# A change to a kernel

A Trainium2 kernel in raw Bass. Each change is traced through the code before it is run; then its result is given, and at the end why.

## The inputs

From the reference program:

~~~python
kernel_name = 'mk_flamingo_gated_d2_seqx_r4_4d8f2a'
~~~

The reference program's inputs, by name, type and shape:

~~~text
x: float32 [8, 256, 256]
ctx_1024: float32 [8, 256, 256]
g_xattn: float32 [2]
g_ffn: float32 [2]
L0_xattn_Wq: float32 [256, 256]
L0_xattn_bq: float32 [256]
L0_xattn_Wk: float32 [256, 256]
L0_xattn_bk: float32 [256]
L0_xattn_Wv: float32 [256, 256]
L0_xattn_bv: float32 [256]
L0_xattn_Wo: float32 [256, 256]
L0_xattn_bo: float32 [256]
L0_ffn_slot_init: float32 [64, 256]
L0_ffn_slot_scale: float32 [64, 1]
L0_ffn_w1: float32 [128, 512]
L0_ffn_b1: float32 [128]
L0_ffn_w2: float32 [64, 128]
L0_ffn_b2: float32 [64]
L0_ffn_gru_wih: float32 [768, 256]
L0_ffn_gru_whh: float32 [768, 256]
L0_ffn_gru_bih: float32 [768]
L0_ffn_gru_bhh: float32 [768]
L0_ffn_wv: float32 [256, 256]
L0_ffn_bv: float32 [256]
L0_ffn_wo: float32 [256, 256]
L0_ffn_bo: float32 [256]
L0_ffn_tau: float32 [1]
L1_xattn_gamma_media: float32 [256]
L1_xattn_beta_media: float32 [256]
L1_xattn_gamma_lat: float32 [256]
L1_xattn_beta_lat: float32 [256]
L1_xattn_Wq: float32 [256, 1024]
L1_xattn_bq: float32 [1024]
L1_xattn_Wkv: float32 [256, 2048]
L1_xattn_bkv: float32 [2048]
L1_xattn_Wo: float32 [1024, 256]
L1_xattn_bo: float32 [256]
L1_ffn_clip_x: float32 [1]
L1_ffn_clip_down: float32 [1]
L1_ffn_w_gate: float32 [704, 256]
L1_ffn_w_up: float32 [704, 256]
L1_ffn_w_down: float32 [256, 704]
~~~

## The kernel

This version passes the check below. Parts that the changes do not touch are left out, as marked.

~~~python
from contextlib import ExitStack
import numpy as np
import concourse.bass as bass
import concourse.mybir as mybir
ALU = mybir.AluOpType
ACT = mybir.ActivationFunctionType
AX_X = mybir.AxisListType.X
F32 = mybir.dt.float32
F32R = mybir.dt.float32r
BF16 = mybir.dt.bfloat16
I8 = mybir.dt.int8
P = 128
B, T, D = 8, 256, 256
NT = B * T // P
TT = T // P
DC = D // P
# ... lines 17 to 19 left out
HP = 2
# ... lines 21 to 23 left out
NS, HID = 64, 128
TOPK = 8
NPAIR = B // 2
# ... lines 27 to 31 left out
INNER = H1 * DH
KEYS = 2 * T
KT = KEYS // P
# ... lines 35 to 38 left out
CH = 512
QMAX = 127.0
def wait(eng, sem, count):
    if isinstance(count, int) and count <= 0:
        return
    eng.wait_ge(sem, count)
# ... lines 45 to 48 left out
def flat(ap):
    return ap.rearrange("p a d -> p (a d)")
def tiles(x_sb, n):
    return flat(x_sb[:, bass.ds(n * TT, TT), :])
# ... lines 53 to 63 stand in the diff
        w_hi, w_lo = (part(1, 1536 * i, 1536).rearrange("p (a c n) -> p a c n", a=3, c=DC) for i in range(2))
        wo = sb("a_wo", [P, DC, D])
        bkq = sb("a_bkq", [P, 2, DC])
        bv_col = sb("a_bv_col", [P, DC])
        bv_wide = sb("a_bv_wide", [P, DC, P])
        bo = sb("a_bo", [P, D])
        minus_half4 = sb("a_minus_half", [P, 4])
        minus_half = minus_half4[:, 0:TT]
        ctx_in = slot["ctx"].rearrange("p (t d) -> p t d", t=TT)
        stats = sb("a_stats", [P, TT, 6])
        moments = sb("a_moments", [P, TT, 2])
        var_eps = sb("a_var_eps", [P, TT])
        rstd = sb("a_rstd", [P, TT])
        xn = slot["woT"].rearrange("p (t d) -> p t d", t=TT)
# ... lines 78 to 80 left out
        k_stack = (shared[2][:, :, :, :].rearrange("p a c n -> p (a c n)").rearrange("p (r t) -> p r t", r=NR), sb("a_k_stack", [P, NR, T], F32R)[:, :, :])
        q_stack = sb("a_q_stack", [P, 2, NR, T], F32R)
        v_ones = sb("a_v_ones", [P, 2, TT, H0, VW])
        neg_max = sb("a_neg_max", [P, 2, TT, HP, 2])
        max_parts = sb("a_max_parts", [P, 2, TT, P], F32R)
        shift = part(1, 4352, 512).rearrange("p (a n) -> p a n", a=2)
        probsT = sb("a_probsT", [P, 2, HG, TT, T])
        oT = sb("a_oT", [P, 2, H0 // HG, T])
        r_sum = sb("a_r_sum", [P, TT, H0])
# ... lines 90 to 106 stand in the diff
                   dve_passed pool_passed sp_passed""".split()
        s = {k: sem("a_" + k) for k in names}
        w1, w2, wih, whh, wv_s, wo_s = (gru[k] for k in ("w1", "w2", "wih", "whh", "wv", "wo"))
        N_SMALL = 12
        SLOT_BANKS = (pK, pV)
        TURNS = [(slot["w1T"], [w1[:, c * P:(c + 1) * P] for c in range(2 * DC)])]
        for dst, src, rows in ((slot["wihT"], wih, 6), (whhT, whh, 6), (woT, wo_s, DC)):
# ... lines 114 to 120 left out
        HALF = 2 * 3 * HP * DMA
# ... lines 122 to 139 left out
        def _(sp):
            later = lambda n: not isinstance(n, int) or n > 0
            x_view = a["x"].rearrange("b (t p) d -> p (b t) d", p=P)
            def load_ctx(n):
                if later(n):
                    pause(sp, s["cT"], n, s["sp_passed"])
                sp.dma_start(ctx_in[:, :, :], a["ctx_1024"][bass.ds(n, 1), :, :].rearrange("a (t p) d -> p (a t) d", p=P)).then_inc(s["ctx"], DMA)
# ... lines 147 to 158 left out
            def load_x(n):
                pause(sp, s["stats"], n, s["sp_passed"])
                sp.dma_start(x_sb[:, bass.ds(TT * n, TT), :], a["x"][bass.ds(n, 1), :, :].rearrange("a (t p) d -> p (a t) d", p=P)).then_inc(s["x"], DMA)
# ... lines 162 to 171 left out
            sp.dma_start(x_sb[:, 0:TT, :], x_view[:, 0:TT, :]).then_inc(s["x0"], DMA)
            sp.dma_start(w_raw[:, 1, :, :], a["L0_xattn_Wk"].rearrange("(c p) n -> p c n", p=P)).then_inc(s["load_k"], DMA)
            sp.dma_start(w_raw[:, 0, :, :], a["L0_xattn_Wq"].rearrange("(c p) n -> p c n", p=P)).then_inc(s["load_q"], DMA)
            for i, name in enumerate(("L0_xattn_bk", "L0_xattn_bq")):
                for j in range(DC):
                    sp.dma_start(bkq[:, i, j:j + 1], a[name][j * P:(j + 1) * P].rearrange("(r e d) -> e d r", e=HP, d=DK), allow_slow_non_contiguous=True).then_inc(s["load_b"], DMA)
            load_ctx(1)
            sp.dma_start(x_sb[:, TT:2 * TT, :], x_view[:, TT:2 * TT, :]).then_inc(s["x1"], DMA)
            sp.dma_start(w_raw[:, 2, :, :], a["L0_xattn_Wv"].rearrange("(c p) n -> p c n", p=P)).then_inc(s["load_v"], DMA)
            sp.dma_start(bv_col[:, :], a["L0_xattn_bv"].rearrange("(c p) -> p c", p=P), allow_slow_non_contiguous=True).then_inc(s["load_v"], DMA)
            sp.dma_start(gates[:, 0:2], a["g_xattn"].partition_broadcast(P)).then_inc(s["load_g"], DMA)
            sp.dma_start(gates[:, 2:4], a["g_ffn"].partition_broadcast(P)).then_inc(s["load_g"], DMA)
            first_stacks()
            load_ctx(2)
            sp.dma_start(x_sb[:, 2 * TT:3 * TT, :], x_view[:, 2 * TT:3 * TT, :]).then_inc(s["x2"], DMA)
            stacks(1, 1, False)
            sp.dma_start(bo[:, :], a["L0_xattn_bo"].partition_broadcast(P)).then_inc(s["load_o"], DMA)
            sp.dma_start(wo[:, :, :], a["L0_xattn_Wo"].rearrange("(c p) n -> p c n", p=P)).then_inc(s["load_o"], DMA)
            for name, dst in (("L0_ffn_w1", gru["w1"]), ("L0_ffn_w2", gru["w2"])):
                sp.dma_start(dst[:, :], a[name]).then_inc(s["next"], DMA)
            for i in range(2):
# ... lines 193 to 195 left out
                sp.dma_start(wih[:, bass.ds(3 * i, 3), :], a["L0_ffn_gru_wih"].rearrange("(r p) d -> p r d", p=P)[:, bass.ds(3 * i, 3), :]).then_inc(s["next"], DMA)
# ... lines 197 to 199 left out
                sp.dma_start(whh[:, bass.ds(3 * i, 3), :], a["L0_ffn_gru_whh"].rearrange("(r p) d -> p r d", p=P)[:, bass.ds(3 * i, 3), :]).then_inc(s["next"], DMA)
# ... lines 201 to 241 left out
                nc.gpsimd.tensor_tensor(rstd[:, :], var_eps[:, :], minus_half[:, :], ALU.pow).then_inc(s["rstd"], 1)
# ... lines 243 to 279 left out
                nc.gpsimd.tensor_tensor(slot["rstd"][:, t4], slot["var_eps"][:, t4], minus_half4[:, :], ALU.pow).then_inc(s["slot_rstd"], 1)
# ... lines 281 to 285 left out
        def _(act):
# ... lines 287 to 299 left out
            def high(n, projected, parts, bank, bias, done):
# ... lines 301 to 303 left out
                if isinstance(n, int) and n == 2:
                    act.wait_ge(s["first_k"], 6 * DMA)
                    act.wait_ge(s["first_q"], 2 * DMA)
# ... lines 307 to 313 left out
            def exps(n, G, r):
                wait(act, s["PV"], G - 1)
                for e in range(HP):
                    act.wait_ge(s["ST"], 2 * n + e + 1)
                    nc.scalar.activation(probsT[:, r // 2 % 2, 2 * (r % 2) + e, :, :], pT[:, e, :, :], ACT.Exp).then_inc(s["exp"], 1)
            def shift_out(b, g):
# ... lines 320 to 322 left out
                nc.scalar.copy(shift[:, buf, :], pO[:, 1, :]).then_inc(s["shift"], 1)
# ... lines 324 to 329 left out
            def group_out(b, par, g, turned):
# ... lines 331 to 333 left out
                nc.scalar.copy(oT[:, par, g, :], pO[:, 0, :]).then_inc(s["oT"], 1)
            def onT_out(m):
                act.wait_ge(s["onT"], m + 1)
                nc.scalar.copy(oT_norm[:, :], pP[:, :]).then_inc(s["onT_sb"], 1)
            def weight_out(i):
# ... lines 339 to 343 left out
                nc.scalar.copy(dst, bank[:, 0:len(source) * P]).then_inc(s["wT_act"], 1)
# ... lines 345 to 369 left out
            act.wait_ge(s["load_k"], DMA)
            weights_hi(1, "wk")
            act.wait_ge(s["load_q"], DMA)
            nc.scalar.mul(w_raw[:, 0, :, :], w_raw[:, 0, :, :], DK ** -0.5).then_inc(s["scale"], 1)
            act.wait_ge(s["scale"], 1)
            weights_hi(0, "wq")
            act.wait_ge(s["load_b"], 4 * DMA)
            nc.scalar.mul(bkq[:, 1, :], bkq[:, 1, :], DK ** -0.5).then_inc(s["bias"], 1)
            act.wait_ge(s["bias"], 1)
# ... lines 379 to 381 left out
            act.wait_ge(s["load_v"], 2 * DMA)
            nc.scalar.copy(w_hi[:, 2, :, :], w_raw[:, 2, :, :]).then_inc(s["wv"], 1)
            q_high(0, 0, pV)
            act.wait_ge(s["ones"], 1)
            v_out(0, 0, pO[:, :, :].rearrange("p a t -> p (a t)"))
            xnT_hi(1, flat(pT[:, 1, :, :]))
            k_high(1, 1, pP)
            q_high(1, 1, pK)
            act.wait_ge(s["load_g"], 2 * DMA)
            nc.scalar.activation(gates[:, :], gates[:, :], ACT.Tanh).then_inc(s["gate"], 1)
# ... lines 392 to 395 left out
            weight_out(NTURN - 2)
            weight_out(NTURN - 1)
            for t in range(TT):
# ... lines 399 to 404 stand in the diff
                dve.wait_ge(s[done], 1)
                for c, j in COLUMNS:
                    last = nc.vector.tensor_tensor(by_place(w_lo[:, i, :, :])[:, c, j, :, :, :], by_head(w_raw[:, i, :, :])[:, c, j, :, :, :],
                                                   by_place(w_hi[:, i, :, :])[:, c, j, :, :, :].bitcast(F32), ALU.subtract)
                last.then_inc(s[done], 1)
            def norm_stats(n):
                if isinstance(n, int) and n < 3:
                    dve.wait_ge(s[("x0", "x1", "x2")[n]], DMA)
                else:
                    pause(dve, s["x"], DMA * n - 2 * DMA, s["dve_passed"])
                for t in range(TT):
                    last = nc.vector.bn_stats(stats[:, t, :], x_sb[:, bass.ds(TT * n + t, 1), :].rearrange("p a d -> p (a d)"))
                last.then_inc(s["stats"], 1)
            def norm_moments(n):
                pause(dve, s["stats"], n + 1, s["dve_passed"])
                for t in range(TT):
                    last = nc.vector.bn_aggr(moments[:, t, :], stats[:, t, :])
                last.then_inc(s["moments"], 1)
                dve.wait_ge(s["moments"], n + 1)
                wait(dve, s["rstd"], n)
                nc.vector.tensor_scalar(var_eps[:, :], moments[:, :, 1], EPS, None, ALU.add).then_inc(s["var"], 1)
            def norm_apply(n):
                dve.wait_ge(s["rstd"], n + 1)
                wait(dve, s["xT"], n)
# ... lines 429 to 431 left out
                last.then_inc(s["xn"], 1)
# ... lines 433 to 448 left out
            def pair_max(n, G, r):
                wait(dve, s["parts"], 2 * G - 2)
                for e in range(HP):
                    dve.wait_ge(s["S"], 2 * n + e + 1)
                    nc.vector.tensor_reduce(neg_max[:, r // 2 % 2, :, e, r % 2], pS[:, e, :, :], AX_X, ALU.max, negate=True).then_inc(s["max"], 1)
# ... lines 454 to 460 left out
            def out_bias(m):
                dve.wait_ge(s["wo"], m + 1)
                if isinstance(m, int) and m == 0:
                    dve.wait_ge(s["bo"], 1)
                wait(dve, s["res"], m)
                nc.vector.tensor_tensor(out_b[:, :, :], pP[:, :].rearrange("p (t d) -> p t d", d=D),
                                        bo[:, None, :].broadcast_to([P, TT, D]), ALU.add).then_inc(s["ob"], 1)
            def bias_out():
                dve.wait_ge(s["bvo"], 1)
                nc.vector.tensor_tensor(bo[:, :], pP[:, 0:D], bo[:, :], ALU.add).then_inc(s["bo"], 1)
            def residual(m):
                dve.wait_ge(s["ob"], m + 1)
                nc.vector.scalar_tensor_tensor(out=tiles(x_sb, m), in0=flat(out_b[:, :, :]), scalar=gates[:, 0:1],
                                               in1=tiles(x_sb, m), op0=ALU.mult, op1=ALU.add).then_inc(s["res"], 1)
            def weight_out(i):
                dst, source = TURNS[i]
                dve.wait_ge(s["wT"], i + 1)
                nc.vector.tensor_copy(dst, pV[:, 0:len(source) * P]).then_inc(s["wT_dve"], 1)
# ... lines 479 to 483 left out
            def slot_norm(p):
# ... lines 485 to 489 left out
                nc.vector.tensor_scalar(slot["var_eps"][:, 4 * p:4 * p + 4], slot["moments"][:, 4 * p:4 * p + 4, 1], EPS, None, ALU.add).then_inc(s["slot_var"], 1)
            def slot_apply(p):
                dve.wait_ge(s["slot_rstd"], p + 1)
                for i in range(4 * p, 4 * p + 4):
                    last = nc.vector.tensor_scalar(xn1[:, i, 0:D], x_sb[:, i, :], slot["moments"][:, i, 0:1], slot["rstd"][:, i:i + 1], ALU.subtract, ALU.mult)
                last.then_inc(s["slot_xn"], 1)
# ... lines 496 to 515 left out
                nc.vector.tensor_tensor(out_b[:, t, :], out_bank(t)[:, 0:D], bo[:, :], ALU.add).then_inc(s["ob"], 1)
# ... lines 517 to 590 left out
            nc.vector.tensor_tensor(w_lo[:, 2, :, :], w_raw[:, 2, :, :], w_hi[:, 2, :, :].bitcast(F32), ALU.subtract).then_inc(s["wv"], 1)
# ... lines 592 to 594 left out
            nc.vector.tensor_copy(bv_wide[:, :, :], bv_col[:, :, None].broadcast_to([P, DC, P])).then_inc(s["bvw"], 1)
# ... lines 596 to 610 left out
            nc.vector.scalar_tensor_tensor(out=slot["bias1"], in0=bias_bank, scalar=1.0 / NS, in1=slot["b1"],
                                           op0=ALU.mult, op1=ALU.add).then_inc(s["bias1"], 1)
# ... lines 613 to 616 left out
        def _(pe):
# ... lines 618 to 657 left out
            def scores(b, par, r):
# ... lines 659 to 665 left out
                for e in range(HP):
                    rows = slice(64 * e, 64 * e + 3 * DK)
                    wait(pe, s["max"], 2 * n - HP + e + 1)
# ... lines 669 to 672 left out
            def shifted_scores(b, par, r):
# ... lines 674 to 676 left out
                for e in range(HP):
                    rows = slice(64 * e, 64 * e + 3 * DK + 2)
                    wait(pe, s["exp"], 2 * n - HP + e + 1)
# ... lines 680 to 700 left out
            def fold_bias():
                pe.wait_ge(s["bvw"], 1)
                pe.wait_ge(s["load_o"], 2 * DMA)
                for c in range(DC):
                    last = nc.tensor.matmul(pP[:, 0:D], bv_wide[:, c, :], wo[:, c, :], start=(c == 0), stop=(c == DC - 1))
                last.then_inc(s["bvo"], 1)
            def turn_out(m, par, t):
                if t == 0 and isinstance(m, int) and m == 0:
                    pe.wait_ge(s["bo"], 1)
                if t == 0:
                    pe.wait_ge(s["oT"], 4 * m + 4)
                    wait(pe, s["ob"], m)
# ... lines 713 to 720 left out
            def out_project(m):
                pe.wait_ge(s["onT_sb"], m + 1)
                if isinstance(m, int) and m == 0:
                    pe.wait_ge(s["load_o"], 2 * DMA)
# ... lines 725 to 729 left out
            def weight_turn(i):
                dst, source = TURNS[i]
                if i == 0:
                    pe.wait_ge(s["next"], 8 * DMA)
# ... lines 734 to 744 left out
            def slot_bias():
                pe.wait_ge(s["mean"], 1)
                pe.wait_ge(s["max"], HP * NR * B)
                for c in range(DC):
                    last = nc.tensor.matmul(bias_bank, slot["w1T"][:, (DC + c) * HID:(DC + c + 1) * HID], slot["mean_s"][:, c:c + 1], start=(c == 0), stop=(c == DC - 1))
                last.then_inc(s["c1"], 1)
            def last_turn_out(t):
                if t == 0:
                    pe.wait_ge(s["oT"], 4 * B)
                    pe.wait_ge(s["max"], HP * NR * B)
# ... lines 755 to 761 left out
                last.then_inc(s["onT"], 1)
            def last_out_project(t):
                pe.wait_ge(s["onT_sb"], B + t)
                for c in range(DC):
# ... lines 766 to 771 stand in the diff
                    if r + AHEAD < NR:
                        scores(b, par, r + AHEAD)
                    if r == 0:
                        group(b - 1, 1 - par, 3)
# ... lines 776 to 826 left out
            pe.wait_ge(s["wk"], 2)
# ... lines 828 to 830 left out
            pe.wait_ge(s["wq"], 2)
            project_q(0, pV, (s["cT_lo"], 1))
            pe.wait_ge(s["wv"], 2)
# ... lines 834 to 846 left out
            pe.wait_ge(s["units"], 2 * HP * DMA)
# ... lines 848 to 852 left out
            last_turn_out(1)
            weight_turn(NTURN - 1)
            slot_bias()
            last_turn_norm(0)
# ... lines 857 to 869 stand in the diff
        whhT, woT, wv = (slot[k] for k in ("whhT", "woT", "wv"))
# ... lines 871 to 877 stand in the diff
        hT = sb("b_hT", [P, 2, 512])
        lm = sb("b_lm", [P, NT, 2, NS])
        top = sb("b_top", [P, NT, TOPK])
# ... lines 881 to 885 left out
        alpha = sb("b_alpha", [P, NPAIR, TT, 2, NS])
        wsum = sb("b_wsum", [P, NPAIR])
        r_wsum = sb("b_r_wsum", [P, NPAIR])
# ... lines 889 to 892 left out
        turned = sb("b_turned", [P, NPAIR, 512])
        rz = xT[:, :, :, :].rearrange("p a c n -> p (a c) n")
        gi = hT[:, :, :].rearrange("p a (b n) -> p (a b) n", n=D)
        cand = gi
        kvn = lm[:, 0:NT // 2, :, :].rearrange("p (t b) c n -> p t (b c n)", t=KT)
        kvf = rz
        diff = ex_top[:, :, :].rearrange("p (a b) n -> p a (b n)", a=NPAIR)
# ... lines 900 to 907 stand in the diff
        s = {k: sem("b_" + k) for k in names}
        CHUNKS = [(lo, lo + 512) for lo in range(0, 3 * INNER, 512)]
        block = ctx.enter_context(nc.Block())
        @block.sync
        def _(sp):
            sp.dma_start(raw1[:, :, 0:INNER], a["L1_xattn_Wq"].rearrange("(c p) n -> p c n", p=P)).then_inc(s["raw"], DMA)
            sp.dma_start(raw1[:, :, INNER:2 * INNER], a["L1_xattn_Wkv"][:, 0:INNER].rearrange("(c p) n -> p c n", p=P)).then_inc(s["raw"], DMA)
            for c in range(DC):
                sp.dma_start(raw_v[c], a["L1_xattn_Wkv"][c * P:(c + 1) * P, INNER:2 * INNER]).then_inc(s["raw_v"], DMA)
            sp.dma_start(clips[:, 0:1], a["L1_ffn_clip_x"].partition_broadcast(P)).then_inc(s["load_c"], DMA)
            sp.dma_start(clips[:, 1:2], a["L1_ffn_clip_down"].partition_broadcast(P)).then_inc(s["load_c"], DMA)
            sp.dma_start(ctx_in[:, :, :], a["ctx_1024"][0, :, :].rearrange("(t p) d -> p t d", p=P)).then_inc(s["ctx"], DMA)
            column = dict(allow_slow_non_contiguous=True)
            for dst, name in ((cols["gamma"][:, 0, :], "gamma_media"), (cols["gamma"][:, 1, :], "gamma_lat"), (cols["beta"][:, 0, :], "beta_media"), (cols["beta"][:, 1, :], "beta_lat")):
                sp.dma_start(dst, a["L1_xattn_" + name].rearrange("(c p) -> p c", p=P), **column).then_inc(s["cols"], DMA)
            sp.dma_start(cols["bq"][:, :], a["L1_xattn_bq"].rearrange("(h p) -> p h", p=P), **column).then_inc(s["cols"], DMA)
            sp.dma_start(cols["bk"][:, :], a["L1_xattn_bkv"][0:INNER].rearrange("(h p) -> p h", p=P), **column).then_inc(s["cols"], DMA)
            sp.dma_start(cols["bv"][:, :], a["L1_xattn_bkv"][INNER:2 * INNER].rearrange("(h p) -> p h", p=P), **column).then_inc(s["cols"], DMA)
            sp.wait_ge(s["cols"], 7 * DMA)
# ... lines 927 to 933 stand in the diff
            t4 = slice(NT - 4, NT)
            pool.wait_ge(s["var"], 1)
            nc.gpsimd.tensor_tensor(rstd[:, t4], var_eps[:, t4], minus_half[:, :], ALU.pow).then_inc(s["rstd"], 1)
            for i in range(3):
                pool.wait_ge(s["c_var"], i + 1)
# ... lines 939 to 950 stand in the diff
            def gelu(p):
                act.wait_ge(s["h"], p + 1)
                if p >= 2:
                    act.wait_ge(s["logits"], p - 1)
                nc.scalar.activation(hT[:, p % 2, :], ps[:, 4 + p % 2, :], ACT.Gelu, bias=bias1[:, 0:1]).then_inc(s["hT"], 1)
            def exps(p):
                act.wait_ge(s["negtop"], p + 1)
                for i in range(4 * p, 4 * p + 4):
                    last = nc.scalar.activation(ex[:, i, :, :], lm[:, i, :, :], ACT.Exp, bias=neg_top[:, i:i + 1], scale=tau[:, 3:4])
                last.then_inc(s["ex"], 1)
            def high(i):
                lo, hi = CHUNKS[i]
                if i == 0:
                    act.wait_ge(s["raw"], 2 * DMA)
                if lo >= 2 * INNER:
                    if i == 4:
                        act.wait_ge(s["raw_v"], 2 * DMA)
# ... lines 968 to 970 left out
                elif hi <= INNER:
                    nc.scalar.mul(w1_hi[:, :, lo:hi], raw1[:, :, lo:hi], DH ** -0.5).then_inc(s["raw_hi"], 1)
                else:
                    nc.scalar.copy(w1_hi[:, :, lo:hi], raw1[:, :, lo:hi]).then_inc(s["raw_hi"], 1)
            def turned_out(p):
                act.wait_ge(s["turned"], p + 1)
                nc.scalar.copy(turned[:, p, :], ps[:, 4 + p, :]).then_inc(s["turned_sb"], 1)
# ... lines 978 to 983 left out
            def slots_out(p):
                act.wait_ge(s["snewT"], p + 1)
                nc.scalar.copy(snewT[:, p, :], ps[:, p, 0:D]).then_inc(s["snewT_sb"], 1)
            def values_out():
                act.wait_ge(s["wvo"], 2)
                nc.scalar.copy(wvo, ps[:, 3, :]).then_inc(s["wvo_sb"], 1)
            def val_out(p):
                act.wait_ge(s["val"], p + 1)
                nc.scalar.copy(val[:, p, :], ps[:, p, 0:D]).then_inc(s["val_sb"], 1)
            def kv_affine():
                act.wait_ge(s["kv"], 1)
                act.wait_ge(s["cols"], 7 * DMA)
                act.wait_ge(s["snew"], 2)
                for side in range(2):
                    last = nc.scalar.activation(kvf[:, 0, side * T:(side + 1) * T], ps[:, 0, side * T:(side + 1) * T], ACT.Identity,
                                                bias=cols["beta"][:, side, 0:1], scale=cols["gamma"][:, side, 0:1])
                last.then_inc(s["kvf"], 1)
# ... lines 1001 to 1007 stand in the diff
            gelu(1)
            x_out(3)
            gelu(2)
# ... lines 1011 to 1019 left out
            act.wait_ge(s["load_c"], 2 * DMA)
            nc.scalar.activation(clips[:, :], clips[:, :], ACT.Sigmoid).then_inc(s["clip"], 1)
# ... lines 1022 to 1048 left out
        def _(dve):
            def norm_last():
                for i in range(NT - 4, NT):
                    last = nc.vector.bn_stats(stats[:, i % 4, :], x_sb[:, i, :])
                last.then_inc(s["stats"], 1)
                dve.wait_ge(s["stats"], 1)
                for i in range(NT - 4, NT):
                    last = nc.vector.bn_aggr(moments[:, i, :], stats[:, i % 4, :])
                last.then_inc(s["moments"], 1)
                dve.wait_ge(s["moments"], 1)
                nc.vector.tensor_scalar(var_eps[:, NT - 4:NT], moments[:, NT - 4:NT, 1], EPS, None, ALU.add).then_inc(s["var"], 1)
            def norm_apply(p):
                dve.wait_ge(s["rstd"], 1)
                for i in range(4 * p, 4 * p + 4):
                    last = nc.vector.tensor_scalar(xn1[:, i, 0:D], x_sb[:, i, :], moments[:, i, 0:1], rstd[:, i:i + 1], ALU.subtract, ALU.mult)
                last.then_inc(s["xn"], 1)
# ... lines 1065 to 1094 left out
            def slot_means(p):
                dve.wait_ge(s["slots"], p + 1)
                nc.vector.tensor_scalar(wsum[:, p:p + 1], ps[:, p, D:D + 1], 1e-8, None, ALU.add).then_inc(s["wsum"], 1)
# ... lines 1098 to 1100 left out
                nc.vector.tensor_scalar(gi[:, p, :], ps[:, p, 0:D], r_wsum[:, p:p + 1], None, ALU.mult).then_inc(s["gi"], 1)
            def hidden_sums():
                dve.wait_ge(s["gh"], 3)
                nc.vector.tensor_tensor(gh_rz[:, :], ps[:, 3, :], gh_rz[:, :], ALU.add).then_inc(s["gh_sb"], 1)
# ... lines 1105 to 1123 left out
            def kv_affine():
# ... lines 1125 to 1129 left out
                last.then_inc(s["kvf1"], 1)
            def kv_low(c):
                dve.wait_ge(s["kv_hi"], c + 1)
                nc.vector.tensor_tensor(c_kv[:, 1, c, :], kvf[:, c, :], c_kv[:, 0, c, :].bitcast(F32), ALU.subtract).then_inc(s["kv_lo"], 1)
# ... lines 1134 to 1136 left out
            def gate_input(p):
                dve.wait_ge(s["grz"], p + 1)
                nc.vector.tensor_tensor(rz[:, p, :], ps[:, p, :], gh_rz[:, :], ALU.add).then_inc(s["rz_pre"], 1)
            def candidate(p):
# ... lines 1141 to 1144 left out
                nc.vector.tensor_tensor(cand[:, p, :], ps[:, 4 + p, 0:D], cand[:, p, :], ALU.add).then_inc(s["n3"], 1)
# ... lines 1146 to 1152 left out
            def residual(b):
                dve.wait_ge(s["out"], b + 1)
                bank = 4 + b // 2 if b % 2 == 0 else b // 2
                nc.vector.scalar_tensor_tensor(out=tiles(x_sb, b), in0=ps[:, bank, :], scalar=g_f,
                                               in1=tiles(x_sb, b), op0=ALU.mult, op1=ALU.add).then_inc(s["res"], 1)
            def low(i):
                lo, hi = CHUNKS[i]
                dve.wait_ge(s["raw_hi"], i + 1)
                nc.vector.scalar_tensor_tensor(out=w1_lo[:, :, lo:hi], in0=raw1[:, :, lo:hi], scalar=DH ** -0.5 if hi <= INNER else 1.0,
                                               in1=w1_hi[:, :, lo:hi].bitcast(F32), op0=ALU.mult, op1=ALU.subtract).then_inc(s["raw_lo"], 1)
# ... lines 1163 to 1209 left out
            dve.wait_ge(s["cols"], 7 * DMA)
            nc.vector.tensor_scalar(cols["bq"][:, :], cols["bq"][:, :], DH ** -0.5, None, ALU.mult).then_inc(s["bq"], 1)
# ... lines 1212 to 1214 left out
            residual(7)
            kv_low(1)
        @block.tensor
        def _(pe):
# ... lines 1219 to 1236 stand in the diff
                if p >= 2:
                    pe.wait_ge(s["lg"], p - 1)
                for i in range(4):
                    last = nc.tensor.matmul(ps[:, 6 + p % 2, i * NS:(i + 1) * NS], hT[:, p % 2, i * P:(i + 1) * P], w2T[:, :],
                                            start=True, stop=True)
                last.then_inc(s["logits"], 1)
            def gather(p):
# ... lines 1244 to 1250 stand in the diff
                                                start=(t == 0), stop=(t == TT - 1))
                last.then_inc(s["slots"], 1)
            def turn_alpha(p):
                if p == 0:
                    pe.wait_ge(s["hT"], NPAIR)
                if p == 2:
                    pe.wait_ge(s["lg"], NPAIR)
                for t in range(TT):
                    last = nc.tensor.transpose(ps[:, 4 + p, (DC + t) * P:(DC + t + 1) * P], alpha[:, p, t, :, :].rearrange("p a s -> p (a s)"), ident[:, :])
                last.then_inc(s["turned_a"], 1)
            def turn_gi(p):
                pe.wait_ge(s["gi"], p + 1)
                for c in range(DC):
                    last = nc.tensor.transpose(ps[:, 4 + p, c * P:(c + 1) * P], gi[:, p, c * P:(c + 1) * P], ident[:, :])
# ... lines 1265 to 1295 left out
            def hidden_gates(bank, lo, hi):
                for c in range(DC):
                    last = nc.tensor.matmul(ps[:, bank, 0:hi - lo], hsT[:, c * P:(c + 1) * P], whhT[:, c * G3 + lo:c * G3 + hi], start=(c == 0), stop=(c == DC - 1))
                last.then_inc(s["gh"], 1)
            def value_bias():
                for k in range(DC):
                    last = nc.tensor.matmul(ps[:, 7, D:2 * D], bv_rows[:, k, :], woT[:, k * D:(k + 1) * D], start=(k == 0), stop=(k == DC - 1))
                last.then_inc(s["gh"], 1)
            def fold_values(d):
                if d == 0:
                    pe.wait_ge(s["gi"], NPAIR)
                for k in range(DC):
                    last = nc.tensor.matmul(ps[:, 3, d * D:(d + 1) * D], wv[:, k, d * P:(d + 1) * P], woT[:, k * D:(k + 1) * D], start=(k == 0), stop=(k == DC - 1))
                last.then_inc(s["wvo"], 1)
            def turn_kv(c):
                if c == 0:
                    pe.wait_ge(s["ctxn"], 1)
                    pe.wait_ge(s["latn"], 1)
                    pe.wait_ge(s["res"], 2)
# ... lines 1315 to 1322 stand in the diff
            logits(0)
            turn_x(3)
            hidden(2)
            logits(1)
# ... lines 1327 to 1333 stand in the diff
            gather(1)
            turn_alpha(1)
            turn_gi(0)
            gather(2)
# ... lines 1338 to 1373 left out
def attention1(nc, a, x_sb, ident, g_x, w_hi, w_lo, c_kv, cols, ctx_in, xT3, amax, ident_b, ones_row, ffn_w, ffn_scales, ffn_w8, wT, xscale, clips, down, wo_raw, raw_v):
    ctx, sems = ExitStack(), []
    with ctx:
        sb = lambda name, shape, dt=F32: ctx.enter_context(nc.sbuf_tensor(name, shape, dt))
        pb = lambda name, shape, dt=F32: ctx.enter_context(nc.psum_tensor(name, shape, dt))
        sem = lambda name: sems.append(nc.alloc_semaphore(name)) or sems[-1]
        wo_hi = sb("c_wo_hi", [P, H1, D], F32R)
        warm = sb("c_warm", [P, 1])
        WO_AT = (0, 3, 5, 9)
        wo_lo = sb("c_wo_lo", [P, H1, D], F32R)
        bo = sb("c_bo", [P, D])
        minus_half = sb("c_minus_half", [P, KT])
        stats = sb("c_stats", [P, KT, 6])
        moments = sb("c_moments", [P, KT, 2])
        var_eps = sb("c_var_eps", [P, KT])
        rstd = sb("c_rstd", [P, KT])
# ... lines 1390 to 1415 left out
        ob = sb("c_ob", [P, TT, D])
# ... lines 1417 to 1425 left out
        pS = pb("c_pS", [P, 2, KEYS])
        pT = pb("c_pT", [P, 2, KEYS])
        pO = pb("c_pO", [P, 512])
        pX = pb("c_pX", [P, TT, D])
        pK = pb("c_pK", [P, 512])
# ... lines 1431 to 1487 left out
        def _(act):
            def kv_affine(n, c, bank=pQ):
                act.wait_ge(s["kv"], DC * (n - 1) + c + 1)
                wait(act, s["kv_lo"], DC * (n - 1) + c)
                for side in range(2):
                    last = nc.scalar.activation(kvf[:, side * T:(side + 1) * T], bank[:, side * T:(side + 1) * T], ACT.Identity,
                                                bias=beta[:, side, c:c + 1], scale=gamma[:, side, c:c + 1])
# ... lines 1495 to 1627 left out
                nc.vector.tensor_scalar(ve[:, :], mo[:, :, 1], EPS, None, ALU.add).then_inc(s["var" + tag], 1)
# ... lines 1629 to 1726 left out
                nc.vector.tensor_tensor(ob[:, :, :], pX[:, :, :], bo[:, None, :].broadcast_to([P, TT, D]), ALU.add).then_inc(s["ob"], 1)
# ... lines 1728 to 2103 left out
def ffn1(nc, a, x_sb, ident, ident_b, ones_row, g_f, scales, wT, dT, dscale, xT3, xscale, clips, out):
    ctx, sems = ExitStack(), []
    with ctx:
        sb = lambda name, shape, dt=F32: ctx.enter_context(nc.sbuf_tensor(name, shape, dt))
        pb = lambda name, shape, dt=F32: ctx.enter_context(nc.psum_tensor(name, shape, dt))
# ... lines 2109 to 2120 left out
        xT = sb("e_xT", [P, 2, DC, CH], BF16)
# ... lines 2122 to 2171 left out
                nc.gpsimd.tensor_copy(xT[:, k % 2, :, :], x8[:, k % 2, :, :]).then_inc(s["xT"], 1)
# ... lines 2173 to 2235 left out
        def _(dve):
# ... lines 2237 to 2239 left out
            nc.vector.tensor_copy(xT[:, 0, :, :], x8[:, 0, :, :]).then_inc(s["xT_first"], 1)
# ... lines 2241 to 2289 left out
            nc.vector.tensor_scalar(fscale[:, :], pY[:, 1, 0:D], xscale[:, 2:3], g_f, ALU.mult, ALU.mult).then_inc(s["fscale"], 1)
# ... lines 2291 to 2301 left out
            def finish(b):
# ... lines 2303 to 2311 left out
                nc.vector.tensor_tensor(x_sb[:, TT * b:TT * (b + 1), :], scaled[:, b % 2, :, :], x_sb[:, TT * b:TT * (b + 1), :], ALU.add).then_inc(s["res"], 1)
# ... lines 2313 to 2319 left out
        def _(pe):
            for n in range(NTILE):
                k, i = divmod(n, FT)
                r = rows_of(i)
                if i == 0:
                    pe.wait_ge(s[("xT_first", "xT")[k > 0]], max(k, 1))
# ... lines 2326 to 2328 left out
                last.then_inc(s["gate"], 1)
# ... lines 2330 to 2357 left out
def program(nc, a, out):
    with ExitStack() as ctx:
        sb = lambda name, shape, dt=F32: ctx.enter_context(nc.sbuf_tensor(name, shape, dt))
        x_sb = sb("x_sb", [P, NT, D])
        ident = sb("ident", [P, P])
        gates = sb("gates", [P, 4])
        gru = {
            "w1": sb("w1", [P, 2 * D]), "w2": sb("w2", [NS, HID]), "wih": sb("wih", [P, 6, D]), "whh": sb("whh", [P, 6, D]),
            "wv": sb("wv0", [P, DC, D]), "wo": sb("wo0", [P, DC, D]),
        }
        xn = sb("xn", [P, NT, D + 1])
        amax = sb("amax", [P, B + 1])
        xscale = sb("xscale", [P, 4])
        ctx_in = sb("ctx_in", [P, TT, D])
        clips = sb("clips", [P, 2])
        c_cols = {k: sb("c_" + k, [P] + n) for k, n in (("gamma", [2, DC]), ("beta", [2, DC]), ("bq", [H1]), ("bk", [H1]), ("bv", [H1]))}
        dscale = sb("ffn_dscale", [P, DC])
        ffn_scales = [sb(name, [P, 2, FT]) for name in ("ffn_wmax", "ffn_wscale", "ffn_winv")]
        ffn_w8 = [gru[name][:, :, :].rearrange("p c n -> p (c n)").bitcast(I8)[:, 0:FT * D].rearrange("p (t d) -> p t d", d=D) for name in ("wv", "wo")]
        raw = {k: gru[k][:, :, :].rearrange("p c n -> p (c n)") for k in ("whh", "wv", "wo")}
        wT = raw["whh"].bitcast(BF16)[:, 0:2 * DC * FF].rearrange("p (k c f) -> p k c f", k=2, c=DC)
        d8 = raw["wv"].bitcast(I8)[:, 0:DC * FF].rearrange("p (c f) -> p c f", c=DC)
        db = (gru["w1"][:, :].bitcast(BF16)[:, 0:FF], raw["wo"].bitcast(BF16)[:, 0:FF])
# ... lines 2381 to 2395 stand in the diff
            dT = wd_raw[:, :, :].rearrange("p c n -> p (c n)").bitcast(BF16)[:, 0:FT * D].rearrange("p (i d) -> p i d", d=D)
            attention1(nc, a, x_sb, ident, gates[:, 1:2], w1_hi, w1_lo, c_kv, c_cols, ctx_in, xT3, amax, ident_b, ones_row, (gru["wih"][:, :, :], gru["whh"][:, :, :]), ffn_scales, ffn_w8, wT, xscale, clips, (wd_raw, d8, db, dscale, dT), wo_raw, raw_v)
            ffn1(nc, a, x_sb, ident, ident_b, ones_row, gates[:, 3:4], ffn_scales, wT, dT, dscale, xT3, xscale, clips, out)
_INS = [
# ... lines 2400 to 2424 left out
~~~

## The check

Each version is built for the chip and then run in the instruction-level simulator with its race detector on. The run must end, and the outputs must be finite and agree with the reference within bounds. A version can fail by a data race, a semaphore race, a deadlock, NaN or inf, wrong values, a read of memory that it has not written, or a refusal by the build. The simulator fills memory that was never written with NaN and refuses most reads of bytes that still belong to an earlier tile.

## Change 1, to the kernel above

~~~diff
--- before.py
+++ after.py
@@ -53,11 +53,10 @@
 def in_turn(batch):
     for b in range(B):
         batch(b, b % 2, b == 0, b == B - 1)
-def attention0(nc, a, x_sb, ident, gates, gru, slot, xn1, shared):
+def attention0(nc, a, x_sb, ident, gates, gru, slot, xn1, shared, xT_first, ps):
     ctx, sems = ExitStack(), []
     with ctx:
         sb = lambda name, shape, dt=F32: ctx.enter_context(nc.sbuf_tensor(name, shape, dt))
-        pb = lambda name, shape, dt=F32: ctx.enter_context(nc.psum_tensor(name, shape, dt))
         sem = lambda name: sems.append(nc.alloc_semaphore(name)) or sems[-1]
         w_raw = slot["whhT"].rearrange("p (a c n) -> p a c n", a=3, c=DC)
         part = lambda t, lo, n: flat(shared[t][:, :, :])[:, lo:lo + n]
@@ -90,17 +89,15 @@
         o_norm = sb("a_o_norm", [P, TT, D])
         oT_norm = sb("a_oT_norm", [P, DC * T])
         out_b = sb("a_out_b", [P, TT, D])
+        warm = sb("a_warm", [P, 1])
         unit = out_b[0:2, 0, :]
         whhT, woT = slot["whhT"], slot["woT"]
         hsT, bv_rows = slot["ctx"][:, 0:DC * P], slot["ctx"][:, DC * P:2 * DC * P].rearrange("p (c n) -> p c n", c=DC)
         slot_stats = sb("a_slot_stats", [P, NT, 6])
-        pS = pb("a_pS", [P, HP, TT, T])
-        pT = pb("a_pT", [P, HP, TT, T])
-        pO = pb("a_pO", [P, 2, T])
-        pP = pb("a_pP", [P, 512])
-        pK = pb("a_pK", [P, 512])
-        pV = pb("a_pV", [P, 512])
-        names = """bvw bvo bo bias x0 x1 x2 x ident ident0 first_k first_q gate load_k load_q load_v load_b load_g load_o ctx next wk wq wv scale
+        pS, pT = (ps[:, i:i + HP, :].rearrange("p e (t k) -> p e t k", t=TT) for i in (0, HP))
+        pO = ps[:, 4, :].rearrange("p (a t) -> p a t", a=2)
+        pP, pK, pV = (ps[:, i, :] for i in (5, 6, 7))
+        names = """warm slot_xT slot_xT_sb bvw bvo bo bias x0 x1 x2 x ident ident0 first_k first_q gate load_k load_q load_v load_b load_g load_o ctx next wk wq wv scale
                    const ones zeros unit units stats moments var rstd xn cT cT_hi cT_lo xT xT_hi xT_lo k k_hi k_lo q q_hi
                    q_lo stack0 stack1 v vb S max parts turned shift shifted0 shifted1 ST exp PV oT oQ rsum on onT onT_sb wo ob res
                    small wT wT_act wT_dve hs tau mean c1 bias1 bvx gh_pre slot_stats slot_moments slot_var slot_rstd slot_xn
@@ -399,6 +396,11 @@
                 act.wait_ge(s["onT"], B + t)
                 nc.scalar.copy(oT_norm[:, :].rearrange("p (c t) -> p c t", c=DC)[:, :, t * P:(t + 1) * P],
                                onT_bank(t).rearrange("p (c t) -> p c t", c=DC)).then_inc(s["onT_sb"], 1)
+            nc.scalar.activation(warm[:, :], minus_half4[:, 0:1], ACT.Gelu).then_inc(s["warm"], 1)
+            act.wait_ge(s["slot_xT"], 1)
+            for c in range(DC):
+                last = nc.scalar.copy(xT_first[c], flat(pS[:, c, :, :]))
+            last.then_inc(s["slot_xT_sb"], 1)
         @block.vector
         def _(dve):
             def weights_lo(i, done):
@@ -766,6 +768,14 @@
                     last = nc.tensor.matmul(out_bank(t)[:, 0:D], oT_norm[:, c * T + t * P:c * T + (t + 1) * P], wo[:, c, :],
                                             start=(c == 0), stop=(c == DC - 1))
                 last.then_inc(s["wo"], 1)
+            def slot_turn(p):
+                pe.wait_ge(s["slot_xn"], p + 1)
+                pe.wait_ge(s["ob"], B + p)
+                pe.wait_ge(s["bias1"], 1)
+                for c in range(DC):
+                    for i in range(4):
+                        last = nc.tensor.transpose(flat((pS, pT)[p][:, c, :, :])[:, i * P:(i + 1) * P], xn1[:, 4 * p + i, c * P:(c + 1) * P], ident[:, :])
+                last.then_inc(s["slot_xT"], 1)
             def last_batch(b, par):
                 for r in range(NR):
                     shifted_scores(b, par, r)
@@ -857,13 +867,14 @@
             last_turn_norm(1)
             last_out_project(0)
             last_out_project(1)
+            slot_turn(0)
+            slot_turn(1)
     nc.clear_and_free_semaphores(sems)
     nc.all_engine_barrier()
-def slots0(nc, a, x_sb, ident, g_f, slot, xn1, w1_hi, w1_lo, ctx_in, clips, c_kv, cols, raw_v):
+def slots0(nc, a, x_sb, ident, g_f, slot, xn1, w1_hi, w1_lo, ctx_in, clips, c_kv, cols, raw_v, xT_first, ps):
     ctx, sems = ExitStack(), []
     with ctx:
         sb = lambda name, shape, dt=F32: ctx.enter_context(nc.sbuf_tensor(name, shape, dt))
-        pb = lambda name, shape, dt=F32: ctx.enter_context(nc.psum_tensor(name, shape, dt))
         sem = lambda name: sems.append(nc.alloc_semaphore(name)) or sems[-1]
         w1T, w2T, wihT, wvo, bvo = (slot[k] for k in ("w1T", "w2T", "wihT", "wvo", "bvo"))
         b2, bih, hs, gh_rz, gh_n, tau, bias1 = (slot[k] for k in ("b2", "bih", "hs", "gh_rz", "gh_n", "tau", "bias1"))
@@ -871,7 +882,6 @@
         hsT, bv_rows = slot["ctx"][:, 0:DC * P], slot["ctx"][:, DC * P:2 * DC * P].rearrange("p (c n) -> p c n", c=DC)
         moments, var_eps, rstd = (slot[k] for k in ("moments", "var_eps", "rstd"))
         raw1 = sb("b_raw1", [P, DC, 2 * INNER])
-        warm = sb("b_warm", [P, 2])
         minus_half = sb("b_minus_half", [P, 4])
         stats = sb("b_stats", [P, 4, 6])
         xT = sb("b_xT", [P, 2, DC, 512])
@@ -900,8 +910,7 @@
         snew = ex[:, 0:NT // 2, :, :].rearrange("p (a b) c n -> p a (b c n)", a=NPAIR)
         snewT = ex[:, NT // 2:NT, :, :].rearrange("p (a b) c n -> p a (b c n)", a=NPAIR)
         val = lm[:, NT // 2:NT, :, :].rearrange("p (a b) c n -> p a (b c n)", a=NPAIR)
-        ps = pb("b_ps", [P, 8, 512])
-        names = """raw raw_v kvf1 ctx load_c clip warm0 warm ones const stats moments var rstd
+        names = """raw raw_v kvf1 ctx load_c clip ones const stats moments var rstd
                    xn xT xT_sb h hT lg logits top lm negtop ex extop sumtop rtop alpha slots wsum rwsum gi
                    turned_a turned turned_sb grz gn rz_pre rz n1 n3 cand diff zd snew snewT snewT_sb val val_sb out
                    res raw_hi raw_lo cols gh gh_sb wvo wvo_sb c_stats c_moments c_var c_rstd ctxn lat latn bq kv kvf kv_hi kv_lo""".split()
@@ -927,7 +936,6 @@
             sp.wait_ge(s["ctx"], DMA)
         @block.gpsimd
         def _(pool):
-            nc.gpsimd.memset(warm[:, :], 0.0).then_inc(s["warm0"], 1)
             nc.gpsimd.memset(minus_half[:, :], -0.5).then_inc(s["const"], 1)
             nc.gpsimd.memset(xn1[:, :, D:D + 1], 1.0).then_inc(s["ones"], 1)
             pool.wait_ge(s["const"], 1)
@@ -939,12 +947,11 @@
                 nc.gpsimd.tensor_tensor(c_rstd[:, i, :], c_var[:, i, :], minus_half[:, 0:TT], ALU.pow).then_inc(s["c_rstd"], 1)
         @block.scalar
         def _(act):
-            act.wait_ge(s["warm0"], 1)
-            nc.scalar.activation(warm[:, 0:1], warm[:, 1:2], ACT.Gelu).then_inc(s["warm"], 1)
             def x_out(p):
-                act.wait_ge(s["xT"], p + 1)
                 if p >= 2:
-                    act.wait_ge(s["h"], p - 1)
+                    act.wait_ge(s["xT"], p - 1)
+                if p == 3:
+                    act.wait_ge(s["h"], 2)
                 for c in range(DC):
                     last = nc.scalar.copy(xT[:, p % 2, c, :], ps[:, 2 * (p % 2) + c, :])
                 last.then_inc(s["xT_sb"], 1)
@@ -1001,7 +1008,6 @@
             def kv_high(c):
                 act.wait_ge(s[("kvf", "kvf1")[c]], 1)
                 nc.scalar.copy(c_kv[:, 0, c, :], kvf[:, c, :]).then_inc(s["kv_hi"], 1)
-            x_out(0)
             x_out(1)
             gelu(0)
             x_out(2)
@@ -1219,18 +1225,18 @@
             def turn_x(p):
                 if p == NPAIR - 1:
                     pe.wait_ge(s["xn"], 1)
-                if p >= 2:
-                    pe.wait_ge(s["xT_sb"], p - 1)
+                if p == 3:
+                    pe.wait_ge(s["xT_sb"], 1)
                 for c in range(DC):
                     for i in range(4):
                         last = nc.tensor.transpose(ps[:, 2 * (p % 2) + c, i * P:(i + 1) * P], xn1[:, 4 * p + i, c * P:(c + 1) * P], ident[:, :])
                 last.then_inc(s["xT"], 1)
             def hidden(p):
-                pe.wait_ge(s["xT_sb"], p + 1)
+                wait(pe, s["xT_sb"], p)
                 if p >= 2:
                     pe.wait_ge(s["hT"], p - 1)
                 for c in range(DC):
-                    last = nc.tensor.matmul(ps[:, 4 + p % 2, :], w1T[:, c * HID:(c + 1) * HID], xT[:, p % 2, c, :], start=(c == 0), stop=(c == DC - 1))
+                    last = nc.tensor.matmul(ps[:, 4 + p % 2, :], w1T[:, c * HID:(c + 1) * HID], xT[:, p % 2, c, :] if p else xT_first[c], start=(c == 0), stop=(c == DC - 1))
                 last.then_inc(s["h"], 1)
             def logits(p):
                 pe.wait_ge(s["hT"], p + 1)
@@ -1244,7 +1250,7 @@
                 pe.wait_ge(s["alpha"], p + 1)
                 if p == 0:
                     pe.wait_ge(s["ones"], 1)
-                    pe.wait_ge(s["xT_sb"], NPAIR)
+                    pe.wait_ge(s["xT_sb"], NPAIR - 1)
                 for par in range(2):
                     for t in range(TT):
                         last = nc.tensor.matmul(ps[NS * par:NS * (par + 1), p, 0:D + 1], alpha[:, p, t, par, :], xn1[:, 4 * p + 2 * par + t, :],
@@ -1315,8 +1321,6 @@
                 for t in range(KT):
                     last = nc.tensor.transpose(ps[:, 4 * c, t * P:(t + 1) * P], kvn[:, t, c * P:(c + 1) * P], ident[:, :])
                 last.then_inc(s["kv"], 1)
-            turn_x(0)
-            turn_x(1)
             hidden(0)
             turn_x(2)
             hidden(1)
@@ -1327,7 +1331,7 @@
             hidden(3)
             logits(2)
             logits(3)
-            pe.wait_ge(s["xT_sb"], NPAIR)
+            pe.wait_ge(s["xT_sb"], NPAIR - 1)
             hidden_gates(3, 0, 2 * D)
             gather(0)
             turn_alpha(0)
@@ -2381,15 +2385,17 @@
         wo_raw = xn[:, :, :].rearrange("p n d -> p (n d)")[:, 0:H1 * D].rearrange("p (h d) -> p h d", d=D)
         xT3 = xn[:, :, :].rearrange("p n d -> p (n d)")[:, 0:DC * B * T].rearrange("p (c t) -> p c t", c=DC)
         raw_v = [gru[name][:, :, :].rearrange("p c n -> p (c n)")[:, 0:INNER] for name in ("wih", "whh")]
+        xT_first = [gru[name][:, :, :].rearrange("p c n -> p (c n)")[:, INNER:INNER + 512] for name in ("wih", "whh")]
         with ExitStack() as split_w:
             w1_hi = split_w.enter_context(nc.sbuf_tensor("w1_hi", [P, DC, 3 * INNER], F32R))
             w1_lo = split_w.enter_context(nc.sbuf_tensor("w1_lo", [P, DC, 3 * INNER], F32R))
             c_kv = split_w.enter_context(nc.sbuf_tensor("c_kv0", [P, 2, DC, KEYS], F32R))
             with ExitStack() as slot_w:
+                ps = slot_w.enter_context(nc.psum_tensor("ab_ps", [P, 8, 512], F32))
                 slot = {k: slot_w.enter_context(nc.sbuf_tensor("s_" + k, [P] + n, F32)) for k, n in SLOT_TILES}
                 slot = {k: v[:, :] if len(v.shape) == 2 else v[:, :, :] for k, v in slot.items()}
-                attention0(nc, a, x_sb, ident, gates, {k: v[:] for k, v in gru.items()}, slot, xn, (w1_hi, w1_lo, c_kv))
-                slots0(nc, a, x_sb, ident, gates[:, 2:3], {**slot, "wv": gru["wv"][:]}, xn, w1_hi, w1_lo, ctx_in, clips, c_kv, c_cols, raw_v)
+                attention0(nc, a, x_sb, ident, gates, {k: v[:] for k, v in gru.items()}, slot, xn, (w1_hi, w1_lo, c_kv), xT_first, ps[:, :, :])
+                slots0(nc, a, x_sb, ident, gates[:, 2:3], {**slot, "wv": gru["wv"][:]}, xn, w1_hi, w1_lo, ctx_in, clips, c_kv, c_cols, raw_v, xT_first, ps[:, :, :])
             ident_b = split_w.enter_context(nc.sbuf_tensor("ident_b", [P, P], BF16))
             ones_row = split_w.enter_context(nc.sbuf_tensor("ones_row", [P, P], F32))
             wd_raw = split_w.enter_context(nc.sbuf_tensor("wd_raw", [P, DC, FF], F32))
~~~

### Trace

1. The hunks in order:
   - `attention0` takes `xT_first` and `ps`, and loses `pb`.
   - It gains `a_warm` [P,1]. `pS`, `pT`, `pO`, `pP`, `pK`, `pV` become views of `ps`, and the semaphores `warm`, `slot_xT`, `slot_xT_sb` are added.
   - The end of its scalar stream gets a Gelu on `warm`, a wait `slot_xT >= 1` and two copies from `pS` to `xT_first`.
   - The tensor stream gets `slot_turn(0)` and `slot_turn(1)` at its end.
   - `slots0` takes the same arguments and drops `b_warm`, `b_ps`, `warm0`, `warm`, the Gelu warm-up, `x_out(0)`, `turn_x(0)` and `turn_x(1)`.
   - The `xT`, `xT_sb` and `h` counts in `x_out`, `turn_x`, `hidden` and `gather`, and before `hidden_gates`, are renumbered.
   - `program` defines `xT_first` over `wih` and `whh`, and allocates `ab_ps` in `slot_w`.

2. PSUM space and views. The old tiles were 2 banks each for `pS` and `pT` (HP=2, TT*T=512 fp32 = 2 KiB), then one each for `pO`, `pP`, `pK`, `pV`: 8 banks. `ab_ps` [P, 8, 512] is 8 banks, as `b_ps` was. The views land on 0-1, 2-3, 4, 5, 6, 7. No view crosses a bank per matmul. `ps[:, 4, :].rearrange("p (a t) -> p a t", a=2)` gives [P,2,256], the old shape. `ab_ps` leaves with `slot_w`, before `attention1` allocates its own. SBUF grows by one [P,1] tile in the first phase and shrinks in the second.

3. Do the `xT_first` bounds fit? `wih` and `whh` are [P, 6, 256] = 1536 columns. `high` treats chunk 4 (`lo = 2048`) as the first with `lo >= 2 * INNER`, so INNER is 1024. The slice is 1024:1536, exactly inside. `raw_v` covers 0:1024, so the `slots0` DMAs into `raw_v` touch other bytes than `hidden(0)` reads.

4. Are `wih` and `whh` still needed when ACT overwrites their tails? Their printed readers are the transposes of `weight_turn`. The last of the `weight_turn` calls, `weight_turn(NTURN - 1)`, is issued on PE before `slot_turn(0)`. The Trainium skill's TensorE page states that MATMULs start and complete in program order, and a transpose is a MATMUL. `act.wait_ge(s["slot_xT"], 1)` can only be met by the last transpose of `slot_turn(0)`, so the weight reads and the DMAs behind `next` precede the overwrite.

5. `slot_turn(0)` waits `slot_xn >= 1`, `ob >= 8`, `bias1 >= 1`, then writes banks 0 and 1, four 128-column pieces each. Former readers of those banks are:
   - DVE's `pair_max`, covered because `last_turn_out` waited `max >= HP * NR * B`.
   - ACT's copy from `onT_bank(t)`, if that lies there (its definition is left out), covered for both t by `onT_sb >= B + t` in `last_out_project`.
   - DVE's read of `bias_bank`, covered by `bias1`.
   - DVE's read of `out_bank(0)`, covered by `ob >= B`. `out_bias` serves m=0..6 and gives 7, so the first last-batch bias makes 8 and the second 9.

   `out_bank(1)` is covered only before `slot_turn(1)`, which waits 9. If it lay in bank 0 or 1 there would be a conflict, but the definition of `out_bank` is left out. The per-p wait fits a bank of `pS` for 0 and outside `pS` for 1, yet that cannot be settled here.

6. `slot_turn(1)` writes banks 2 and 3. ACT's `exps` read `pT`. `last_turn_out(0)` waited `oT >= 4 * B`, and those outputs follow PV products fed by every exp. ACT's copies meanwhile read banks 0 and 1, so no bank is shared between the two engines. The transposes read `xn1[:, 4..7, 0:D]`, behind `slot_xn >= 2`.

7. Can the new waits hang? DVE raises `slot_xn`, `ob` and `bias1`, and nothing printed on DVE waits on `slot_xT`. `bias1` follows `c1`, raised by `slot_bias()` earlier on PE. `ob` 8 and 9 follow `wo`, raised by `last_out_project(0)` and `(1)`, which need `onT_sb`; ACT raises that before its new wait. No cycle results.

8. Does the Gelu read written bytes? `minus_half4` is filled by Pool before its `pow` work. By then ACT has waited `onT` for the last batch, which descends from `xn`, which descends from `rstd`, raised by a Pool instruction that reads this constant. The read is ordered through that chain. Gelu(-0.5) is finite, `warm` is never read, and its operands are SBUF.

9. The phase boundary. `slot_xT` reaches 2 and `slot_xT_sb` 1 with no waiter for those values. Between phases stand the end of the block, the clearing and `nc.all_engine_barrier()`. The `xn1` rows written by `slot_apply` already cross that boundary without a further wait in `slots0`, as do the slot weights. The old `b_warm` increment also had no printed waiter. Banks 2-3 and `xT_first` cross the same way.

10. `slots0`, counts by hand.
    - ACT: `x_out(1)` has no wait, reads banks 2-3 and raises `xT_sb` to 1. `x_out(2)` waits `xT >= 1`, raised by `turn_x(2)`. `x_out(3)` waits `xT >= 2` and `h >= 2`.
    - PE: `hidden(0)` has no wait (`count <= 0` returns) and reads `xT_first`. `turn_x(2)` writes banks 0-1, last read by ACT in the earlier phase. `hidden(1)` waits `xT_sb >= 1`. `turn_x(3)` waits the same before rewriting banks 2-3. `hidden(2)` waits 2, `hidden(3)` waits 3.

11. Was a needed guard lost with `h >= p - 1` for p=2? That protected `xT[:, 0]` against `hidden(0)`, which now reads `xT_first`; `x_out(2)` is the first writer of `xT[:, 0]`. For p=3, `xT[:, 1]` is read by `hidden(1)`, the second `h`; the wait for 2 closes it.

12. Do the end counts agree? `x_out` runs for 1, 2, 3, so `xT_sb` ends at 3 = NPAIR - 1. The two waits on `xT_sb` written with `NPAIR - 1` stand before `hidden_gates(3, ...)` and in `gather(0)`, which reuse banks 3 and 0. A left-out wait for 4 would hang; none is printed.

13. Values. `xT_first[c]` holds xn1 rows 0..3, column block c, transposed in the order `turn_x(0)` used. `hidden(0)` pairs it with `w1T[:, c * HID:(c + 1) * HID]`, as before. Both operands are fp32 and 2-D. `turn_x(2)` reads rows applied in the earlier phase, and only p=3 needs `xn >= 1`, which is kept.

14. Weighing: no fault follows from the printed lines. The riskiest new access is `slot_turn(0)` writing banks 0-1 behind the last batch's bank readers, closed by `pe.wait_ge(s["ob"], B + p)` with `bias1` and the earlier `max` waits, up to the unseen place of `out_bank(1)`. The forecast is that the version passes.

Verdict before the run: it passes the check (chance of passing: 86 in 100).

### Result

The version passed the check. It also gave the right result on a Trainium2 chip.

## Why change 1 passed

A near version read memory that it had not written, or went out of bounds:

~~~text
RuntimeError: Attempt to read data for psum tensor b_ps (id: 7) accessed memory that's potentially conflicting with
  - a_pT (line 60, 
~~~

From that version to this one (the hunks that bear on the fault; 2 others are left out):

~~~diff
--- before.py
+++ after.py
@@ -96,10 +95,7 @@
         hsT, bv_rows = slot["ctx"][:, 0:DC * P], slot["ctx"][:, DC * P:2 * DC * P].rearrange("p (c n) -> p c n", c=DC)
         slot_stats = sb("a_slot_stats", [P, NT, 6])
-        pS = pb("a_pS", [P, HP, TT, T])
-        pT = pb("a_pT", [P, HP, TT, T])
-        pO = pb("a_pO", [P, 2, T])
-        pP = pb("a_pP", [P, 512])
-        pK = pb("a_pK", [P, 512])
-        pV = pb("a_pV", [P, 512])
+        pS, pT = (ps[:, i:i + HP, :].rearrange("p e (t k) -> p e t k", t=TT) for i in (0, HP))
+        pO = ps[:, 4, :].rearrange("p (a t) -> p a t", a=2)
+        pP, pK, pV = (ps[:, i, :] for i in (5, 6, 7))
         names = """warm slot_xT slot_xT_sb bvw bvo bo bias x0 x1 x2 x ident ident0 first_k first_q gate load_k load_q load_v load_b load_g load_o ctx next wk wq wv scale
                    const ones zeros unit units stats moments var rstd xn cT cT_hi cT_lo xT xT_hi xT_lo k k_hi k_lo q q_hi
@@ -916,5 +911,4 @@
         snewT = ex[:, NT // 2:NT, :, :].rearrange("p (a b) c n -> p a (b c n)", a=NPAIR)
         val = lm[:, NT // 2:NT, :, :].rearrange("p (a b) c n -> p a (b c n)", a=NPAIR)
-        ps = pb("b_ps", [P, 8, 512])
         names = """raw raw_v kvf1 ctx load_c clip ones const stats moments var rstd
                    xn xT xT_sb h hT lg logits top lm negtop ex extop sumtop rtop alpha slots wsum rwsum gi
@@ -2398,8 +2392,9 @@
             c_kv = split_w.enter_context(nc.sbuf_tensor("c_kv0", [P, 2, DC, KEYS], F32R))
             with ExitStack() as slot_w:
+                ps = slot_w.enter_context(nc.psum_tensor("ab_ps", [P, 8, 512], F32))
                 slot = {k: slot_w.enter_context(nc.sbuf_tensor("s_" + k, [P] + n, F32)) for k, n in SLOT_TILES}
                 slot = {k: v[:, :] if len(v.shape) == 2 else v[:, :, :] for k, v in slot.items()}
-                attention0(nc, a, x_sb, ident, gates, {k: v[:] for k, v in gru.items()}, slot, xn, (w1_hi, w1_lo, c_kv), xT_first)
-                slots0(nc, a, x_sb, ident, gates[:, 2:3], {**slot, "wv": gru["wv"][:]}, xn, w1_hi, w1_lo, ctx_in, clips, c_kv, c_cols, raw_v, xT_first)
+                attention0(nc, a, x_sb, ident, gates, {k: v[:] for k, v in gru.items()}, slot, xn, (w1_hi, w1_lo, c_kv), xT_first, ps[:, :, :])
+                slots0(nc, a, x_sb, ident, gates[:, 2:3], {**slot, "wv": gru["wv"][:]}, xn, w1_hi, w1_lo, ctx_in, clips, c_kv, c_cols, raw_v, xT_first, ps[:, :, :])
             ident_b = split_w.enter_context(nc.sbuf_tensor("ident_b", [P, P], BF16))
             ones_row = split_w.enter_context(nc.sbuf_tensor("ones_row", [P, P], F32))
~~~

The place that could most easily have broken is `x_out(1)` in `slots0`. With `turn_x(1)` removed, nothing in that phase writes banks 2-3 before `nc.scalar.copy(xT[:, p % 2, c, :], ps[:, 2 * (p % 2) + c, :])` reads them. Their data comes from `slot_turn(1)` in `attention0`, which writes `pT`.

In the near version `pT` was `pb("a_pT", [P, HP, TT, T])` and `slots0` read its own `pb("b_ps", [P, 8, 512])`. The message says that a read of `b_ps` met memory potentially conflicting with `a_pT`. The instruction is not named, but it is likely `x_out(1)`, the first ACT read of those banks. The deciding rule is the checker's: most reads of bytes that still belong to an earlier tile are refused.

Here `ps = slot_w.enter_context(nc.psum_tensor("ab_ps", [P, 8, 512], F32))` outlives both phases. `pT` is a view of `ps[:, 2:4, :]`, and `slots0` receives the same `ps`, so writer and reader name one tensor. Order across the phases comes from the end of the block and `nc.all_engine_barrier()`. The other handed-over data, `xT_first`, lies in `wih` and `whh`, which `program` owns. Whether the near version would give right values on a chip was not run.

The trace in hindsight. Steps 2, 9 and 10 carry the answer: one `ab_ps` tensor, banks 2-3 carried over the phase boundary, and `x_out(1)` reading them with no wait. The trace never states the ownership rule that makes the shared tensor necessary. Step 9 closes the handover with "Banks 2-3 and `xT_first` cross the same way", which argues order and not ownership, and the last step ranks `slot_turn(0)` as the riskier access.

Step 5 left `out_bank(1)` open because its definition is not printed; the clean run with the race detector settles that doubt for the simulator. Step 8 placed the fill of `minus_half4` before Pool's `pow` on lines left out. Step 12 rested on printed waits alone, and the finished run shows that no left-out wait hangs.

To carry over. When one phase of a raw kernel leaves data in PSUM for the next, check that the writer and the first reader use the same allocated tensor and not two tensors at the same banks, as well as that a barrier orders them.
